# A change to a kernel

A Trainium2 kernel in raw Bass. Each change is traced through the code before it is run; then its result is given, and at the end why.

## The inputs

From the reference program:

~~~python
kernel_name = 'mk_gnn_resnorm_d2_gnn_r64_b9f274'
~~~

The reference program's inputs, by name, type and shape:

~~~text
x: float32 [100000, 128]
src: int32 [25000]
dst: int32 [25000]
edge_attr_3: float32 [25000, 3]
L0_gnn_W1: float32 [128, 131]
L0_gnn_b1: float32 [128]
L0_gnn_W2: float32 [128, 256]
L1_gnn_Wq: float32 [3, 128, 128]
L1_gnn_bq: float32 [3, 128]
L1_gnn_Wk: float32 [3, 128, 128]
L1_gnn_bk: float32 [3, 128]
L1_gnn_Wv: float32 [3, 128, 128]
L1_gnn_bv: float32 [3, 128]
L1_gnn_Ws: float32 [3, 128, 128]
L1_gnn_bs: float32 [3, 128]
~~~

## The kernel

This version passes the check below. Parts that the changes do not touch are left out, as marked.

~~~python
import numpy as np
import concourse.bass as bass
from concourse import mybir
from concourse.alu_op_type import AluOpType as ALU
from contextlib import ExitStack
FP32 = mybir.dt.float32
BF16 = mybir.dt.bfloat16
I32 = mybir.dt.int32
U8 = mybir.dt.uint8
ACT = mybir.ActivationFunctionType
N_NODES, N_EDGES, D = 100000, 25000, 128
P = 128
J = 4
T = P * J
NT = -(-N_EDGES // T)
# ... lines 16 to 18 left out
LAYERS = 3
DENSE_TILES = -(-N_NODES // T)
UNROLL = 4
# ... lines 22 to 27 stand in the diff
def gnn_program(nc, x, xsrc_idx, xdst_idx, slot_ids, dst_pad, wT, w1a, w1b, w2a, w2b,
                wqT, wkT, bq, wv, bv, ws, bs, bs_col, out):
    ctx = ExitStack()
    with ctx:
        def sb(name, shape, dt=FP32):
            return ctx.enter_context(nc.sbuf_tensor(name, shape, dt))
        def pb(name, shape=(P, 512), dt=FP32):
            return ctx.enter_context(nc.psum_tensor(name, list(shape), dt))
        def sem(name):
            return ctx.enter_context(nc.semaphore(name))
# ... lines 38 to 44 left out
        scat_d = nc.dram_tensor("scat_d", (NT, P, J), I32).ap()
        ord_d = nc.dram_tensor("ord_d", (1, NS), U8).ap()
        ident = sb("ident", [P, P])
        one = sb("one", [1, P])
        w1a_s, w2a_s, w2b_s = sb("w1a_s", [P, D]), sb("w2a_s", [P, D]), sb("w2b_s", [P, D])
# ... lines 50 to 59 stand in the diff
        endcol = sb("endcol", [P, NC])
# ... lines 61 to 71 left out
        xr = sb("xr", [P, 4, J, D])
        xT = sb("xT", [P, 2, T])
        yb = sb("yb", [P, J, D])
        x1 = sb("x1", [P, 4, J, D])
# ... lines 76 to 93 stand in the diff
        g2T = sb("g2T", [P, 2, T])
        rr = sb("rr", [P, 4, J, D])
        r1, r2 = rr[:, 0:2], rr[:, 2:4]
        mrow = sb("mrow", [P, 2, J, D])
        sel = sb("sel", [P, 2, J, P])
# ... lines 99 to 105 left out
        wqT_s, wkT_s = sb("wqT_s", [P, LAYERS, D]), sb("wkT_s", [P, LAYERS, D + 1])
        bq_s = sb("bq_s", [P, LAYERS])
        minus = sb("minus", [P, 800])
        lg = sb("lg", [P, 2, J])
# ... lines 110 to 125 stand in the diff
                step(i, i % UNROLL, lambda s, i=i: 0 <= i - s < NT)
            with eng.Fori(LO // UNROLL, HI // UNROLL) as r:
                for u in range(UNROLL):
                    step(r * UNROLL + u, u, lambda s: True)
            for i in range(HI, NT + SMAX):
                step(i, i % UNROLL, lambda s, i=i: 0 <= i - s < NT)
        def settle(eng):
            eng.sem_inc(s_passed, 1)
        def after(eng, chain, n):
            if not (isinstance(n, int) and n <= 0):
                eng.wait_ge(chain, n)
        def count(base, t, k=1):
            return t * k + (base + k)
        def slot_count(base, t, u, ring, by=16):
# ... lines 140 to 165 stand in the diff
                if on(4):
# ... lines 167 to 172 left out
            if on(1):
                t, k = i - 1, (u - 1) % 2
                pe.wait_ge(xT_r, count(b0, t))
# ... lines 176 to 191 stand in the diff
                    mm = nc.tensor.transpose(bank[2][:, j * P:(j + 1) * P], x1[:, k, j, :], ident[:, :])
                mm.then_inc(dC, 1)
            if on(3):
                t, k = i - 3, (u - 3) % 2
                pe.wait_ge(x1T_r, count(b0, t))
                pe.wait_ge(xT_r, count(b0, min(i, NT - 1) if isinstance(i, int) else i))
                if on(4) and not on(0):
                    pe.wait_ge(h1T_r, count(b0, t - 1))
                nc.tensor.matmul(bank[0][:, :], ws_s[:, 0, :], x1T[:, k, :], start=True, stop=True).then_inc(dD, 1)
# ... lines 201 to 220 stand in the diff
                t, k = i, u % 2
                act.wait_ge(dA, count(b0, t))
                if on(2):
                    act.wait_ge(dB, count(b0, t - 2))
# ... lines 225 to 237 left out
            if on(4):
                t, k = i - 4, (u - 4) % 2
                act.wait_ge(dE, count(b0, t))
# ... lines 241 to 305 stand in the diff
        m_out = [sem(f"m_out{k}") for k in range(4)]
        g_in = [sem(f"g_in{k}") for k in range(4)]
        f_in = [sem(f"f_in{k}") for k in range(2)]
# ... lines 309 to 311 left out
        s_e, s_a, s_v = ([sem(f"S_{w}{n}") for n in range(m)] for w, m in (("pe", 8), ("act", 7), ("dve", 1)))
# ... lines 313 to 315 left out
        t_out = [sem(f"t_out{k}") for k in range(2)]
        t_e, t_v = ([sem(f"T_{w}{n}") for n in range(3)] for w in ("pe", "dve"))
        t_a = sem("t_a")
        ai_in = [sem(f"ai_in{k}") for k in range(4)]
# ... lines 320 to 326 stand in the diff
        b_a = sem("b_a")
        bi_in = [sem(f"bi_in{k}") for k in range(4)]
        s_tail, s_row, s_crow, s_col, s_chain = (sem(n) for n in ("s_tail", "s_row", "s_crow", "s_col", "s_chain"))
        s_lt, s_exp, s_al, s_at, s_arg = (sem(n) for n in ("s_lt", "s_exp", "s_al", "s_at", "s_arg"))
        s_p0, s_p1, s_p2, s_ordout, s_ordin, s_scout = (sem(n) for n in ("s_p0", "s_p1", "s_p2", "s_ordout", "s_ordin", "s_scout"))
        s_prep, s_fixi, s_fixg, s_fixw, s_fd, s_fc, s_fo, s_wt = (sem(n) for n in (
            "s_prep", "s_fixi", "s_fixg", "s_fixw", "s_fd", "s_fc", "s_fo", "s_wt"))
# ... lines 334 to 340 stand in the diff
            for s, n in pairs:
# ... lines 342 to 348 stand in the diff
        def a_end(l):
            return ([(ah_out[k], in_slot(4, k, l + 1)) for k in range(4)]
                    + [(as_out[k], in_slot(2, k, l + 1)) for k in range(2)]
# ... lines 352 to 397 left out
        def over_chunks_pe(pe, q, kind, o):
# ... lines 399 to 410 left out
            for k in range(2):
                mm = nc.tensor.matmul(bank[7][0:HC, k:k + 1], crow[0:1, f + k * HC:f + (k + 1) * HC], one[0:1, 0:1],
                                      start=True, stop=True)
# ... lines 414 to 419 stand in the diff
                sp.dma_start(a[:, :], b).then_inc(s_w, 16)
            for a, b in ((ws_s, ws), (wv_s, wv), (wqT_s, wqT), (wkT_s, wkT)):
                sp.dma_start(a[:, :, :], b).then_inc(s_w, 16)
            sp.dma_start(bq_s[:, :], bq).then_inc(s_w, 16)
            sp.dma_start(bscol_s[:, :], bs_col).then_inc(s_w, 16)
            for a, shift in ((dp, 0), (di, 1), (dn, 2)):
# ... lines 426 to 437 stand in the diff
            sp.dma_start(bass.AP(ord_d.tensor, 0, [[P, HC], [HC * P, 2], [1, P]]), ordb[:, :, :]).then_inc(s_ordout, 16)
            sp.wait_ge(s_ordout, 16)
            sp.dma_start(ordrow[:, :], bass.AP(ord_d.tensor, 0, [[0, P], [1, NS]])).then_inc(s_ordin, 16)
# ... lines 441 to 492 left out
            def dst_step(i, u, on):
# ... lines 494 to 507 left out
                if on(1):
                    t, k = i - 1, (u - 1) % 2
                    k4 = (u - 1) % 4
                    sp.wait_ge(tg_in[k4], slot_count(0, t, k4, 4, 128))
# ... lines 512 to 520 stand in the diff
            pipeline(sp, dst_step)
# ... lines 522 to 533 left out
            for l in range(LAYERS):
                fix(l)
                def a_step(i, u, on, l=l):
# ... lines 537 to 550 left out
                    if on(1):
                        t, k = i - 1, (u - 1) % 4
                        sp.wait_ge(ag_in[k], slot_count(in_slot(4, k, l, 64), t, k, 4, 64))
                        settle(sp)
# ... lines 555 to 561 stand in the diff
                        node_store(sp, 3, i, u, on)
                pipeline(sp, a_step)
                wait_all(sp, a_end(l))
# ... lines 565 to 577 stand in the diff
                            sp.wait_ge(b_e[0], count(b0, t - 4))
                            if tail:
                                sp.wait_ge(b_v[2], (t - 4) * KT + (b0 + 2))
# ... lines 581 to 596 left out
        def _(gp):
# ... lines 598 to 630 left out
            def dst_step(i, u, on):
                if on(-1):
                    t, k = i + 1, (u + 1) % 4
                    k2 = (u + 1) % 2
# ... lines 635 to 649 left out
            for l in range(LAYERS):
# ... lines 651 to 654 left out
                def a_step(i, u, on, l=l):
                    if on(-1):
# ... lines 657 to 662 left out
                        for j in range(J):
                            gp.indirect_dma_start(er[:, k, j, 0:D], None, U[l],
                                                  bass.IndirectOffsetOnAxis(gi[:, k, j:j + 1], 0)).then_inc(ag_in[k], 16)
                pipeline(gp, a_step)
                wait_all(gp, a_end(l))
# ... lines 668 to 678 stand in the diff
                                              None, bounds_check=N_NODES - 1, oob_is_err=False).then_inc(s_fin[k2], 16)
            pipeline(gp, out_step)
            wait_all(gp, [(s_fin[k], in_slot(2, k, 1, 64)) for k in range(2)])
        @block.tensor
# ... lines 683 to 691 stand in the diff
                mm = nc.tensor.matmul(bank[6][0:1, n * HC:(n + 1) * HC], ccol[:, n:n + 1], ident[0:HC, 0:HC],
# ... lines 693 to 775 left out
            def dst_step(i, u, on):
# ... lines 777 to 785 left out
                if on(1):
                    t, k, k4 = i - 1, (u - 1) % 2, (u - 1) % 4
# ... lines 788 to 795 left out
                if on(2):
                    t, k = i - 2, u % 2
# ... lines 798 to 804 stand in the diff
                        mm = nc.tensor.matmul(bank[5][:, c], g1T[:, k, c], w2b_s[:, :], start=False, stop=True)
# ... lines 806 to 808 left out
            for l in range(LAYERS):
                b0 = l * NT
                def a_step(i, u, on, l=l, b0=b0):
                    if l == 0:
                        node_pe(pe, 3, i, u, on)
                    if on(1):
                        t, k, k4 = i - 1, (u - 1) % 2, (u - 1) % 4
# ... lines 816 to 823 left out
                    if on(2):
                        t, k = i - 2, u % 2
                        pe.wait_ge(a_a, count(b0, t))
# ... lines 827 to 841 stand in the diff
# ... lines 842 to 850 left out
                def b_step(i, u, on, l=l, b0=b0):
                    if on(1):
                        t, k, k4 = i - 1, (u - 1) % 2, (u - 1) % 4
# ... lines 854 to 873 left out
# ... lines 874 to 886 stand in the diff
                        act.wait_ge(s_e[2], count(0, i - 2))
                    nc.scalar.activation(eT[:, u % 2, :], bank[3][:, :], ACT.Copy).then_inc(s_a[0], 1)
                node_act(act, 1, i, u, on)
# ... lines 890 to 896 stand in the diff
                    if on(3):
                        act.wait_ge(S_out[0][k], slot_count(0, t - 2, k, 2))
                    nc.scalar.activation(mrow[:, k], chunk_rows(bank[4][:, :]), ACT.Relu).then_inc(s_a[1], 1)
# ... lines 900 to 921 left out
                if on(5):
                    t, k = i - 5, (u - 5) % 2
                    act.wait_ge(s_e[7], count(0, t))
                    if on(7):
                        act.wait_ge(S_out[3][k], slot_count(0, t - 2, k, 2))
                    nc.scalar.activation(r2[:, k], chunk_rows(bank[5][:, :]), ACT.Copy).then_inc(s_a[6], 1)
# ... lines 928 to 933 stand in the diff
                    if on(2):
                        act.wait_ge(t_e[2], count(0, i - 2))
                    nc.scalar.activation(eT[:, u % 2, :], bank[3][:, :], ACT.Copy).then_inc(t_a, 1)
# ... lines 937 to 957 stand in the diff
                nc.scalar.activation(va[:, :, :], va[:, :, :], ACT.Exp).then_inc(s_exp, 1)
                def b_step(i, u, on, l=l, b0=b0):
                    if on(2):
                        t, k = i - 2, u % 2
                        act.wait_ge(b_v[2], count(b0, t))
                        if on(4):
                            act.wait_ge(b_out[k], slot_count(in_slot(2, k, l), t - 2, k, 2))
                        nc.scalar.activation(e1[:, k], mrow[:, k], ACT.Relu).then_inc(b_a, 1)
                if l < LAYERS - 1:
# ... lines 967 to 985 stand in the diff
            link(nc.vector.tensor_scalar(notstart[:, :, :], va[:, :, :], -1.0, 1.0, ALU.mult, ALU.add))
            link(nc.vector.tensor_scalar(notlast[:, :, :], last[:, :, :], -1.0, 1.0, ALU.mult, ALU.add))
            link(nc.vector.tensor_scalar(nb[:, :, :], va[:, :, :], -BIG, None, ALU.mult))
# ... lines 989 to 995 left out
            link(nc.vector.reduce_max(ccol[:, 2:4], last[:, :, :], mybir.AxisListType.X))
            link(nc.vector.tensor_scalar(ccol[:, 2:4], ccol[:, 2:4], 0.0, None, ALU.is_equal))
            nc.vector.tensor_copy(va[:, :, :], last[:, :, :]).then_inc(s_p1, 1)
# ... lines 999 to 1010 stand in the diff
            nc.vector.tensor_copy(idx_all[:, :], bank[2][:, 0:NC]).then_inc(s_p2, 1)
            link(nc.vector.tensor_copy(nostart_row[:, :], bank[6][0:1, 0:NC]))
            link(nc.vector.tensor_copy(nolast_row[:, :], bank[6][0:1, NC:2 * NC]))
# ... lines 1014 to 1028 left out
            def src_step(i, u, on):
                node_dve1(dve, 1, i, u, on)
                if on(1):
# ... lines 1032 to 1048 stand in the diff
                if on(0):
# ... lines 1050 to 1053 left out
                if on(1):
# ... lines 1055 to 1060 left out
                    carry(dve, t, k, bank[4], t_v[1], t * 4)
                if on(2):
# ... lines 1063 to 1077 stand in the diff
            dve.wait_ge(s_fd, 16)
            nc.vector.tensor_scalar(alpha_c[:, :], slot_all[:, :], float(NS + 1), None, ALU.add).then_inc(s_fc, 1)
# ... lines 1080 to 1084 left out
            for l in range(LAYERS):
                b0 = l * NT
                def a_step(i, u, on, l=l, b0=b0):
# ... lines 1088 to 1093 left out
                    if on(2):
                        t, k = i - 2, u % 2
                        k4 = (u - 2) % 4
                        at = t * 5 + b0 * 5
# ... lines 1098 to 1100 left out
                        for j in range(J):
                            nc.vector.tensor_tensor_reduce(
                                out=junk[:, j, :], in0=bank[4 + j // 2][:, (j % 2) * (D + 1):(j % 2 + 1) * (D + 1)],
                                in1=er[:, k4, j, :], scale=float(D) ** -0.5, scalar=0.0, op0=ALU.mult, op1=ALU.add,
# ... lines 1105 to 1115 stand in the diff
                wait_all(dve, a_end(l))
# ... lines 1117 to 1132 left out
                def b_step(i, u, on, l=l, b0=b0):
                    tail = l == LAYERS - 1
# ... lines 1135 to 1146 left out
                    if on(2):
                        t, k, k4 = i - 2, u % 2, (u - 2) % 4
# ... lines 1149 to 1155 left out
                        else:
                            at = t * KT + b0
                            after(dve, b_v[2], at)
                            dve.wait_ge(rows_in[k4], slot_count(in_slot(4, k4, 2 + 3 * l), t, k4, 4, 48))
# ... lines 1160 to 1172 stand in the diff
    import numpy as _np
# ... lines 1174 to 1180 left out
    src, dst = get["src"], get["dst"]
# ... lines 1182 to 1213 left out
~~~

## The check

Each version is built for the chip and then run in the instruction-level simulator with its race detector on. The run must end, and the outputs must be finite and agree with the reference within bounds. A version can fail by a data race, a semaphore race, a deadlock, NaN or inf, wrong values, a read of memory that it has not written, or a refusal by the build. The simulator fills memory that was never written with NaN and refuses most reads of bytes that still belong to an earlier tile.

## Change 1, to the kernel above

~~~diff
--- before.py
+++ after.py
@@ -22,6 +22,10 @@
 SMIN, SMAX = -2, 8
 LO = SMAX
 HI = LO + UNROLL * ((NT + SMIN - LO) // UNROLL)
+SPLIT = 96
+SKIP_AT = LAYERS * (D + 1)
+LAST_AT = SKIP_AT + LAYERS * D
+NBIAS = LAST_AT + D
 BIG = 1.0e30
 EPS = 1e-5
 SKIP = 1.0e6
@@ -50,10 +54,9 @@
         w1b_s = sb("w1b_s", [4, D])
         ws_s, wv_s = sb("ws_s", [P, LAYERS, D]), sb("wv_s", [P, LAYERS, D])
         a_s = sb("a_s", [P, LAYERS, D + 1])
-        arow_s = sb("arow_s", [1, LAYERS, D + 1])
         bscol_s = sb("bscol_s", [P, LAYERS])
-        brow_s = sb("brow_s", [P, LAYERS, J, D])
-        b3row_s = sb("b3row_s", [P, J, D])
+        biases = sb("biases", [SPLIT, NBIAS], BF16)
+        parts = sb("parts", [SPLIT, P], BF16)
         ordrow = sb("ordrow", [P, NS], U8)
         firstm = sb("firstm", [P, NS], U8)
         ordcol = sb("ordcol", [P, NC])
@@ -76,18 +79,19 @@
         x1T = sb("x1T", [P, 2, T])
         h1T = sb("h1T", [P, 2, T])
         h2T = sb("h2T", [P, 2, T])
-        zb = sb("zb", [P, J, D])
+        zb = sb("zb", [P, 2, J, D])
         ob = sb("ob", [P, 2, J, D])
         stat = sb("stat", [P, 2, J, 6])
         mv = sb("mv", [P, 2, J, 2])
-        rs, ri = sb("rs", [P, 2, J]), sb("ri", [P, 2, J])
+        rs, ri = sb("rs", [P, 2, J]), sb("ri", [P, 2, 2, J])
+        fbias = sb("fbias", [P, 2, J])
         eps_s = sb("eps_s", [P, 1])
         gi = sb("gi", [P, 4, J], I32)
         gm = sb("gm", [P, 4, J], I32)
         slotv = sb("slotv", [P, 4, J])
         er = sb("er", [P, 4, J, D + 1])
         eT = sb("eT", [P, 2, T])
-        ey = sb("ey", [P, J, D])
+        ey = sb("ey", [P, 2, J, D])
         e1 = sb("e1", [P, 2, J, D])
         e1T = sb("e1T", [P, 2, T])
         g1T = sb("g1T", [P, 2, T])
@@ -110,16 +114,17 @@
         junk = sb("junk", [P, J, D + 1])
         estat = sb("estat", [P, J, 6])
         emv = sb("emv", [P, J, 2])
-        ers, eri = sb("ers", [P, J]), sb("eri", [P, J])
+        ers, eri, ebias = sb("ers", [P, J]), sb("eri", [P, 2, J]), sb("ebias", [P, 2, J])
         bank = [pb(f"bank{k}") for k in range(8)]
         s_w, s_b, s_seg, s_mapset, s_id, s_iota = (sem(n) for n in ("s_w", "s_b", "s_seg", "s_mapset", "s_id", "s_iota"))
         x_in = [sem(f"x_in{k}") for k in range(4)]
         o_out = [sem(f"o_out{k}") for k in range(2)]
         dA, dB, dC, dD, dE, dF = (sem(f"pe_d{n}") for n in "ABCDEF")
         xT_r, x1T_r, h1T_r, h2T_r = (sem(n) for n in ("xT_r", "x1T_r", "h1T_r", "h2T_r"))
-        sqB, sqF = sem("sqB"), sem("sqF")
-        cB, cF = sem("cB"), sem("cF")
-        KB, KF, KT = 5, 6, 6
+        cN = sem("cN")
+        sqN, oN = sem("sqN"), sem("oN")
+        KN, KT = 6, 6
+        Z, Y, X1 = 1, 2, 6
         block = ctx.enter_context(nc.Block())
         def pipeline(eng, step):
             for i in range(SMIN, LO):
@@ -140,26 +145,44 @@
             return (t - u) * (by // ring) + (base + by)
         def in_slot(ring, u, phases, by=16):
             return by * phases * len(range(u, NT, ring))
+        def bias_rows(at, n, copies):
+            return biases[:, at:at + n].unsqueeze(1).broadcast_to([SPLIT, copies, n])
         NODE_PHASES = DENSE_TILES // NT
         def node_row(ph, t):
             return (ph * NT + t) * T if not isinstance(t, int) else min((ph * NT + t) * T, N_NODES - T)
         def rows_of(a, r0):
             return a[bass.ds(r0, T), :].rearrange("(p j) f -> p j f", p=P)
+        def first_part(ph, t, step):
+            return t * KN + (ph * (NT + 4) * KN + step)
+        def last_part(ph, t, step):
+            return t * KN + ((ph * (NT + 4) + 4) * KN + step)
         def node_load(sp, ph, i, u, on):
             if on(-2):
                 t, k = i + 2, (u + 2) % 4
                 if not isinstance(t, int) or t >= 4:
-                    sp.wait_ge(cB, count(ph * NT * KB, t - 4, KB))
+                    sp.wait_ge(cN, first_part(ph, t - 4, Y))
                 sp.dma_start(xr[:, k], rows_of(x, node_row(ph, t))).then_inc(x_in[k], 16)
         def node_store(sp, ph, i, u, on):
-            if on(6):
-                t, k = i - 6, (u - 6) % 2
-                sp.wait_ge(cF, count(ph * NT * KF, t, KF))
+            if on(7):
+                t, k = i - 7, (u - 7) % 2
+                sp.wait_ge(oN, count(ph * NT, t))
                 if isinstance(t, int) and ph * NT + t == DENSE_TILES - 1:
                     sp.wait_ge(o_out[1 - k], in_slot(2, 1 - k, ph + 1))
                 sp.dma_start(rows_of(out, node_row(ph, t)), ob[:, k]).then_inc(o_out[k], 16)
         def node_pe(pe, ph, i, u, on):
             b0 = ph * NT
+            if on(5):
+                t, k = i - 5, (u - 5) % 2
+                pe.wait_ge(h2T_r, count(b0, t))
+                pe.wait_ge(x1T_r, count(b0, min(i - 3, NT - 1) if isinstance(i, int) else i - 3))
+                if on(6) and not on(3):
+                    pe.wait_ge(cN, last_part(ph, t - 1, Z))
+                nc.tensor.matmul(bank[2][:, :].rearrange("p (j f) -> p j f", j=J), parts[:, :],
+                                 bias_rows(LAST_AT, D, J), start=True, stop=False)
+                for j in range(J):
+                    mm = nc.tensor.matmul(bank[2][:, j * P:(j + 1) * P], h2T[:, k, j * P:(j + 1) * P], ws_s[:, 2, :],
+                                          start=False, stop=j == J - 1)
+                mm.then_inc(dF, 1)
             if on(0):
                 t, k = i, u % 4
                 pe.wait_ge(x_in[k], slot_count(in_slot(4, k, ph), t, k, 4))
@@ -176,16 +199,16 @@
                 if on(5):
                     pe.wait_ge(h2T_r, count(b0, i - 5))
                 elif on(2):
-                    pe.wait_ge(cB, (i - 2) * KB + b0 * KB + 1)
+                    pe.wait_ge(cN, first_part(ph, i - 2, Y))
                 for j in range(J):
                     mm = nc.tensor.matmul(bank[1][:, j * P:(j + 1) * P], xT[:, k, j * P:(j + 1) * P], w2a_s[:, :],
                                           start=True, stop=True)
                 mm.then_inc(dB, 1)
             if on(2):
                 t, k = i - 2, (u - 2) % 4
-                pe.wait_ge(cB, count(b0 * KB, t, KB))
-                if on(6):
-                    pe.wait_ge(cF, b0 * KF + (i - 6) * KF + 1)
+                pe.wait_ge(cN, first_part(ph, t, X1))
+                if on(5):
+                    pe.wait_ge(cN, last_part(ph, i - 5, Z))
                 elif on(3):
                     pe.wait_ge(x1T_r, count(b0, i - 3))
                 for j in range(J):
@@ -201,20 +224,10 @@
             if on(4):
                 t, k = i - 4, (u - 4) % 2
                 pe.wait_ge(h1T_r, count(b0, t))
-                pe.wait_ge(cB, (min(i - 1, NT - 1) if isinstance(i, int) else i - 1) * KB + (b0 * KB + 1))
+                pe.wait_ge(cN, first_part(ph, min(i - 1, NT - 1) if isinstance(i, int) else i - 1, Y))
                 if on(5) and not on(1):
                     pe.wait_ge(h2T_r, count(b0, t - 1))
                 nc.tensor.matmul(bank[1][:, :], ws_s[:, 1, :], h1T[:, k, :], start=True, stop=True).then_inc(dE, 1)
-            if on(5):
-                t, k = i - 5, (u - 5) % 2
-                pe.wait_ge(h2T_r, count(b0, t))
-                pe.wait_ge(x1T_r, count(b0, min(i - 2, NT - 1) if isinstance(i, int) else i - 2))
-                if on(6) and not on(2):
-                    pe.wait_ge(cF, b0 * KF + (t - 1) * KF + 1)
-                for j in range(J):
-                    mm = nc.tensor.matmul(bank[2][:, j * P:(j + 1) * P], h2T[:, k, j * P:(j + 1) * P], ws_s[:, 2, :],
-                                          start=True, stop=True)
-                mm.then_inc(dF, 1)
         def node_act(act, ph, i, u, on):
             b0 = ph * NT
             if on(0):
@@ -241,65 +254,78 @@
                 if on(6):
                     act.wait_ge(dF, count(b0, t - 2))
                 nc.scalar.activation(h2T[:, k, :], bank[1][:, :], ACT.Relu, bias=bscol_s[:, 1:2]).then_inc(h2T_r, 1)
-        def moments(dve, src, st, m, chain, at):
+        def node_out(act, ph, i, u, on):
+            if on(6):
+                t, k = i - 6, (u - 6) % 2
+                act.wait_ge(cN, last_part(ph, t, KN))
+                if on(8):
+                    act.wait_ge(o_out[k], slot_count(in_slot(2, k, ph), t - 2, k, 2))
+                for j in range(J):
+                    op = nc.scalar.activation(ob[:, k, j, :], zb[:, k, j, :], ACT.Identity,
+                                              scale=ri[:, (u - 1) % 2, 0, j:j + 1], bias=fbias[:, k, j:j + 1])
+                op.then_inc(oN, 1)
+        def moments(dve, rows, chain, at):
             dve.wait_ge(chain, at)
-            for j in range(J):
-                op = nc.vector.bn_stats(st[:, j, :], src[:, j, :])
+            for src, st, m in rows:
+                for j in range(J):
+                    op = nc.vector.bn_stats(st[:, j, :], src[:, j, :])
             op.then_inc(chain, 1)
             dve.wait_ge(chain, at + 1)
             settle(dve)
-            for j in range(J):
-                op = nc.vector.bn_aggr(m[:, j, :], st[:, j, :])
+            for src, st, m in rows:
+                for j in range(J):
+                    op = nc.vector.bn_aggr(m[:, j, :], st[:, j, :])
             op.then_inc(chain, 1)
-        def root(m, r, done):
-            nc.scalar.activation(r, m[:, :, 1], ACT.Sqrt, bias=eps_s[:, 0:1]).then_inc(done, 1)
-        def normalise(dve, src, dst, m, r, inv, chain, at):
-            nc.vector.reciprocal(inv, r).then_inc(chain, 1)
-            dve.wait_ge(chain, at + 1)
-            for j in range(J):
-                op = nc.vector.tensor_scalar(dst[:, j, :], src[:, j, :], m[:, j, 0:1], inv[:, j:j + 1],
-                                             ALU.subtract, ALU.mult)
-            op.then_inc(chain, 1)
+        def root(variance, r, done):
+            nc.scalar.activation(r, variance, ACT.Sqrt, bias=eps_s[:, 0:1]).then_inc(done, 1)
+        def minus_mean(out, m, inv):
+            return nc.vector.scalar_tensor_tensor(out, m[:, :, 0], -1.0, inv, ALU.mult, ALU.mult)
+        def halves(on):
+            return slice(0 if on(5) else 1, 2 if on(1) else 1)
         def node_sqrt(act, ph, i, u, on):
-            b0 = ph * NT
-            if on(1):
-                act.wait_ge(cB, (i - 1) * KB + (b0 * KB + 3))
-                root(mv[:, 1], rs[:, 1], sqB)
-            if on(5):
-                act.wait_ge(cF, (i - 5) * KF + (b0 * KF + 4))
-                root(mv[:, 0], rs[:, 0], sqF)
+            if on(1) or on(5):
+                act.wait_ge(cN, first_part(ph, i - 1, 4))
+                root(mv[:, halves(on), :, 1], rs[:, halves(on)], sqN)
         def node_dve1(dve, ph, i, u, on):
             b0 = ph * NT
-            if on(1):
-                t, k = i - 1, (u - 1) % 4
-                at = t * KB + b0 * KB
-                after(dve, cB, at)
-                dve.wait_ge(dB, count(b0, t))
-                nc.vector.scalar_tensor_tensor(yb[:, :, :], bank[1][:, :].rearrange("p (j f) -> p j f", j=J), 0.0,
-                                               xr[:, k], ALU.max, ALU.add).then_inc(cB, 1)
-                moments(dve, yb, stat[:, 1], mv[:, 1], cB, at + 1)
+            if not (on(1) or on(5)):
+                return
+            at = first_part(ph, i - 1, 0)
+            after(dve, cN, at)
+            rows = []
             if on(5):
                 t, k4, k2 = i - 5, (u - 5) % 4, (u - 5) % 2
-                at = t * KF + b0 * KF
-                after(dve, cF, at)
                 dve.wait_ge(dF, count(b0, t))
-                nc.vector.tensor_tensor(zb[:, :, :], bank[2][:, :].rearrange("p (j f) -> p j f", j=J),
-                                        x1[:, k4], ALU.add).then_inc(cF, 1)
-                dve.wait_ge(cF, at + 1)
-                nc.vector.tensor_tensor(zb[:, :, :], zb[:, :, :], b3row_s[:, :, :], ALU.add).then_inc(cF, 1)
-                moments(dve, zb, stat[:, 0], mv[:, 0], cF, at + 2)
+                if on(7):
+                    dve.wait_ge(oN, count(b0, t - 2))
+                nc.vector.tensor_tensor(zb[:, k2], bank[2][:, :].rearrange("p (j f) -> p j f", j=J),
+                                        x1[:, k4], ALU.add).then_inc(cN, 1)
+                rows.append((zb[:, k2], stat[:, 0], mv[:, 0]))
+            else:
+                dve.sem_inc(cN, 1)
+            if on(1):
+                dve.wait_ge(dB, count(b0, i - 1))
+                nc.vector.scalar_tensor_tensor(yb[:, :, :], bank[1][:, :].rearrange("p (j f) -> p j f", j=J), 0.0,
+                                               xr[:, (u - 1) % 4], ALU.max, ALU.add).then_inc(cN, 1)
+                rows.append((yb, stat[:, 1], mv[:, 1]))
+            else:
+                dve.wait_ge(cN, at + 1)
+                dve.sem_inc(cN, 1)
+            moments(dve, rows, cN, at + 2)
         def node_dve2(dve, ph, i, u, on):
-            b0 = ph * NT
+            if not (on(1) or on(5)):
+                return
+            at, r = first_part(ph, i - 1, 0), u % 2
+            dve.wait_ge(sqN, count(ph * (NT + 4), i - 1))
+            nc.vector.reciprocal(ri[:, r, halves(on)], rs[:, halves(on)]).then_inc(cN, 1)
+            dve.wait_ge(cN, at + 5)
+            if on(5):
+                op = minus_mean(fbias[:, (u - 5) % 2], mv[:, 0], ri[:, r, 0])
             if on(1):
-                t, k = i - 1, (u - 1) % 4
-                dve.wait_ge(sqB, count(b0, t))
-                normalise(dve, yb, x1[:, k], mv[:, 1], rs[:, 1], ri[:, 1], cB, t * KB + (b0 * KB + 3))
-            if on(5):
-                t, k2 = i - 5, (u - 5) % 2
-                dve.wait_ge(sqF, count(b0, t))
-                if on(7):
-                    dve.wait_ge(o_out[k2], slot_count(in_slot(2, k2, ph), t - 2, k2, 2))
-                normalise(dve, zb, ob[:, k2], mv[:, 0], rs[:, 0], ri[:, 0], cF, t * KF + (b0 * KF + 4))
+                for j in range(J):
+                    op = nc.vector.tensor_scalar(x1[:, (u - 1) % 4, j, :], yb[:, j, :], mv[:, 1, j, 0:1],
+                                                 ri[:, r, 1, j:j + 1], ALU.subtract, ALU.mult)
+            op.then_inc(cN, 1)
         def edge_rows(a, t, base=0):
             return a[bass.ds(t * T + base, T), :].rearrange("(j p) f -> p j f", p=P)
         i_in = [sem(f"i_in{k}") for k in range(4)]
@@ -320,7 +346,7 @@
         ag_in = [sem(f"ag_in{k}") for k in range(4)]
         ah_out = [sem(f"ah_out{k}") for k in range(4)]
         as_out = [sem(f"as_out{k}") for k in range(2)]
-        a_e, a_v = ([sem(f"A_{w}{n}") for n in range(3)] for w in ("pe", "dve"))
+        a_e, a_v = ([sem(f"A_{w}{n}") for n in range(m)] for w, m in (("pe", 3), ("dve", 2)))
         a_a = sem("a_a")
         b_out = [sem(f"b_out{k}") for k in range(2)]
         b_e, b_v = ([sem(f"B_{w}{n}") for n in range(m)] for w, m in (("pe", 2), ("dve", 3)))
@@ -334,7 +360,9 @@
         s_fin = [sem(f"s_fin{k}") for k in range(2)]
         s_vl = sem("s_vl")
         s_passed = sem("s_passed")
-        S_sq, T_sq, B_sq = sem("S_sq"), sem("T_sq"), sem("B_sq")
+        e_sq = sem("e_sq")
+        e_o = sem("e_o")
+        a_k = sem("a_k")
         def chunk_rows(v):
             return v.rearrange("p (j f) -> p j f", j=J)
         def wait_all(eng, pairs):
@@ -342,7 +370,7 @@
                 eng.wait_ge(s, n)
         def node_end(ph):
             return [(o_out[k], in_slot(2, k, ph + 1)) for k in range(2)]
-        prep_end = [(s_w, 160), (s_p0, 1), (s_prep, 1), (s_ordin, 16), (s_scout, 16), (s_mapset, 16)]
+        prep_end = [(s_w, 160), (s_p0, 2), (s_prep, 1), (s_ordin, 16), (s_scout, 16), (s_mapset, 16)]
         map_end = [(m_out[k], in_slot(4, k, 1, 64)) for k in range(4)] + node_end(0)
         src_end = [(q[k], in_slot(2, k, 1)) for q in S_out for k in range(2)] + node_end(1)
         dst_end = [(q[k], in_slot(2, k, 1)) for q in (t_out, f_out) for k in range(2)] + node_end(2)
@@ -414,6 +442,9 @@
             mm.then_inc(s_col, 1)
         def ends_view(shift):
             return bass.AP(dst_pad.tensor, shift, [[P, HC], [HC * P, 2], [1, P]])
+        bias_raw = sel.rearrange("p a j e -> p (a j e)")[0:SPLIT, 0:NBIAS]
+        bias_rest = rr.rearrange("p a j e -> p (a j e)")[0:SPLIT, 0:NBIAS]
+        bq_wide = x1[:, 0].rearrange("p j f -> p (j f)")[:, 0:LAYERS * SPLIT]
         @block.sync
         def _(sp):
             for a, b in ((w1a_s, w1a), (w1b_s, w1b), (w2a_s, w2a), (w2b_s, w2b)):
@@ -426,12 +457,8 @@
                 sp.dma_start(a[:, :, :], ends_view(shift)).then_inc(s_seg, 16)
             sp.dma_start(slot_all[:, :].rearrange("p (t j) -> p t j", j=J),
                          slot_ids.rearrange("t p j -> p t j")).then_inc(s_seg, 16)
-            for l in range(LAYERS):
-                for j in range(J):
-                    sp.dma_start(brow_s[:, l, j, :],
-                                 bass.AP(bs.tensor, l * D, [[0, P], [1, D]])).then_inc(s_b, 16)
-                    sp.dma_start(mrow[:, 0, j, :] if l == 0 else mrow[:, 1, j, :] if l == 1 else r1[:, 0, j, :],
-                                 bass.AP(bv.tensor, l * D, [[0, P], [1, D]])).then_inc(s_b, 16)
+            sp.dma_start(bias_raw[:, SKIP_AT:LAST_AT], bass.AP(bs.tensor, 0, [[0, SPLIT], [1, LAYERS * D]])).then_inc(s_b, 16)
+            sp.dma_start(bias_rest[:, 0:LAYERS * D], bass.AP(bv.tensor, 0, [[0, SPLIT], [1, LAYERS * D]])).then_inc(s_b, 16)
             sp.wait_ge(s_p0, 1)
             sp.dma_start(map_d.rearrange("(p n) o -> p (n o)", p=125), minus[0:125, :]).then_inc(s_mapset, 16)
             sp.wait_ge(s_p1, 1)
@@ -512,9 +539,9 @@
                     settle(sp)
                     sp.dma_start(found_d[bass.ds(t, 1)].rearrange("o p j -> p (o j)"), found[:, k, :]).then_inc(
                         f_out[k], 16)
-                if on(3):
-                    t, k = i - 3, (u - 3) % 2
-                    sp.wait_ge(t_v[2], count(0, t, 5))
+                if on(4):
+                    t, k = i - 4, u % 2
+                    sp.wait_ge(e_o, count(0, t))
                     settle(sp)
                     sp.dma_start(edge_rows(U[0], t), e1[:, k]).then_inc(t_out[k], 16)
                 node_store(sp, 2, i, u, on)
@@ -555,7 +582,7 @@
                         sp.dma_start(edge_rows(hs_d, t), er[:, k, :, 0:D]).then_inc(ah_out[k], 16)
                     if on(3):
                         t, k = i - 3, (u - 3) % 2
-                        sp.wait_ge(a_v[2], count(b0, t))
+                        sp.wait_ge(a_k, count(b0, t))
                         settle(sp)
                         sp.dma_start(edge_rows(skip_d, t), mrow[:, k]).then_inc(as_out[k], 16)
                     if l == 0:
@@ -565,13 +592,6 @@
                 def b_step(i, u, on, l=l):
                     b0 = l * NT
                     tail = l == LAYERS - 1
-                    if tail and on(-2):
-                        t, k = i + 2, (u + 2) % 4
-                        if not isinstance(t, int) or t >= 4:
-                            sp.wait_ge(s_fin[k % 2], slot_count(0, t - 4, k % 2, 2, 64))
-                            settle(sp)
-                        sp.dma_start(gi[:, k, :], scat_d[bass.ds(t, 1)].rearrange("o p j -> p (o j)")).then_inc(
-                            bi_in[k], 16)
                     if on(-2):
                         t, k = i + 2, (u + 2) % 4
                         if not isinstance(t, int) or t >= 4:
@@ -668,11 +688,11 @@
                 if l < LAYERS - 1:
                     wait_all(gp, b_end(l))
             def out_step(i, u, on):
-                if on(3):
-                    t, k = i - 3, (u - 3) % 4
-                    k2 = (u - 3) % 2
+                if on(4):
+                    t, k = i - 4, u % 4
+                    k2 = u % 2
                     gp.wait_ge(bi_in[k], slot_count(0, t, k, 4))
-                    gp.wait_ge(b_v[2], t * KT + ((LAYERS - 1) * NT + KT))
+                    gp.wait_ge(e_o, count(NT, t))
                     settle(gp)
                     for j in range(J):
                         gp.indirect_dma_start(out, bass.IndirectOffsetOnAxis(gi[:, k, j:j + 1], 0), e1[:, k2, j, :],
@@ -683,9 +703,11 @@
         def _(pe):
             pe.wait_ge(s_id, 5)
             pe.wait_ge(s_w, 160)
+            pe.wait_ge(s_p0, 2)
             for l in range(LAYERS):
                 nc.tensor.matmul(bank[l][:, 0:D + 1], wqT_s[:, l, :], wkT_s[:, l, :], start=True, stop=True)
-                mm = nc.tensor.matmul(bank[3 + l][0:1, 0:D + 1], bq_s[:, l:l + 1], wkT_s[:, l, :], start=True, stop=True)
+                mm = nc.tensor.matmul(bank[3 + l][0:SPLIT, 0:D + 1], bq_wide[:, l * SPLIT:(l + 1) * SPLIT], wkT_s[:, l, :],
+                                      start=True, stop=True)
             mm.then_inc(s_wt, 1)
             pe.wait_ge(s_p1, 1)
             for n in range(4):
@@ -798,7 +820,7 @@
                     pe.wait_ge(t_a, count(0, t))
                     pe.wait_ge(t_v[1], count(0, t, 4))
                     if on(3):
-                        pe.wait_ge(t_v[2], count(0, t - 1, 5))
+                        pe.wait_ge(t_v[2], (t - 1) * 5 + 1)
                     for j in range(J):
                         c = slice(j * P, (j + 1) * P)
                         nc.tensor.matmul(bank[5][:, c], eT[:, k, c], w2a_s[:, :], start=True, stop=False)
@@ -827,15 +849,20 @@
                         if on(3):
                             pe.wait_ge(a_v[0], count(b0 * 5, t - 1, 5) - 1)
                         for j in range(J):
-                            ps = bank[4 + j // 2][:, (j % 2) * (D + 1):(j % 2 + 1) * (D + 1)]
-                            nc.tensor.matmul(ps, eT[:, k, j * P:(j + 1) * P], a_s[:, l, :], start=True, stop=False)
-                            mm = nc.tensor.matmul(ps, one[0:1, :], arow_s[0:1, l, :], start=False, stop=True)
+                            ps = bank[4 + j // 2][:, 0:2 * (D + 1)].rearrange("p (j f) -> p j f", j=2)
+                            if j % 2 == 0:
+                                nc.tensor.matmul(ps, parts[:, :], bias_rows(l * (D + 1), D + 1, 2),
+                                                 start=True, stop=False)
+                            mm = nc.tensor.matmul(ps[:, j % 2, :], eT[:, k, j * P:(j + 1) * P], a_s[:, l, :],
+                                                  start=False, stop=j % 2 == 1)
                         mm.then_inc(a_e[1], 1)
                         if on(3):
-                            pe.wait_ge(a_v[2], count(b0, t - 1))
+                            pe.wait_ge(a_k, count(b0, t - 1))
+                        nc.tensor.matmul(chunk_rows(bank[6][:, :]), parts[:, :], bias_rows(SKIP_AT + l * D, D, J),
+                                         start=True, stop=False)
                         for j in range(J):
                             mm = nc.tensor.matmul(bank[6][:, j * P:(j + 1) * P], eT[:, k, j * P:(j + 1) * P],
-                                                  ws_s[:, l, :], start=True, stop=True)
+                                                  ws_s[:, l, :], start=False, stop=j == J - 1)
                         mm.then_inc(a_e[2], 1)
                 pipeline(pe, a_step)
                 wait_all(pe, a_end(l))
@@ -874,13 +901,20 @@
                 wait_all(pe, b_end(l))
         @block.scalar
         def _(act):
+            def edge_out(k):
+                for j in range(J):
+                    op = nc.scalar.activation(e1[:, k, j, :], ey[:, k, j, :], ACT.Identity,
+                                              scale=eri[:, k, j:j + 1], bias=ebias[:, k, j:j + 1])
+                op.then_inc(e_o, 1)
             wait_all(act, prep_end)
             def map_step(i, u, on):
+                node_out(act, 0, i, u, on)
                 node_act(act, 0, i, u, on)
                 node_sqrt(act, 0, i, u, on)
             pipeline(act, map_step)
             wait_all(act, map_end)
             def src_step(i, u, on):
+                node_out(act, 1, i, u, on)
                 if on(0):
                     act.wait_ge(s_e[0], count(0, i))
                     if on(2):
@@ -890,7 +924,7 @@
                 node_sqrt(act, 1, i, u, on)
                 if on(1):
                     act.wait_ge(s_v[0], (i - 1) * 5 + 3)
-                    root(emv, ers[:, :], S_sq)
+                    root(emv[:, :, 1], ers[:, :], e_sq)
                 if on(1):
                     t, k = i - 1, (u - 1) % 2
                     act.wait_ge(s_e[1], count(0, t))
@@ -928,6 +962,13 @@
             pipeline(act, src_step)
             wait_all(act, src_end)
             def dst_step(i, u, on):
+                if on(3):
+                    t, k = i - 3, (u - 3) % 2
+                    act.wait_ge(t_v[2], count(0, t, 5))
+                    if on(5):
+                        act.wait_ge(t_out[k], slot_count(0, t - 2, k, 2))
+                    edge_out(k)
+                node_out(act, 2, i, u, on)
                 node_act(act, 2, i, u, on)
                 if on(0):
                     act.wait_ge(t_e[0], count(0, i))
@@ -937,21 +978,29 @@
                 node_sqrt(act, 2, i, u, on)
                 if on(2):
                     act.wait_ge(t_v[2], (i - 2) * 5 + 3)
-                    root(emv, ers[:, :], T_sq)
+                    root(emv[:, :, 1], ers[:, :], e_sq)
             pipeline(act, dst_step)
             wait_all(act, dst_end)
             for l in range(LAYERS):
                 b0 = l * NT
                 def a_step(i, u, on, l=l, b0=b0):
                     if l == 0:
+                        node_out(act, 3, i, u, on)
                         node_act(act, 3, i, u, on)
-                        node_sqrt(act, 3, i, u, on)
                     if on(1):
                         t, k = i - 1, (u - 1) % 2
                         act.wait_ge(a_e[0], count(b0, t))
                         if on(3):
                             act.wait_ge(a_e[2], count(b0, t - 2))
                         nc.scalar.activation(eT[:, k, :], bank[3][:, :], ACT.Copy).then_inc(a_a, 1)
+                    if l == 0:
+                        node_sqrt(act, 3, i, u, on)
+                    if on(2):
+                        t, k = i - 2, u % 2
+                        act.wait_ge(a_e[2], count(b0, t))
+                        if on(4):
+                            act.wait_ge(as_out[k], slot_count(in_slot(2, k, l), t - 2, k, 2))
+                        nc.scalar.activation(mrow[:, k], chunk_rows(bank[6][:, :]), ACT.Copy).then_inc(a_k, 1)
                 pipeline(act, a_step)
                 wait_all(act, a_end(l))
                 act.wait_ge(s_arg, l + 1)
@@ -967,19 +1016,41 @@
                     pipeline(act, b_step)
                     wait_all(act, b_end(l))
             def out_step(i, u, on):
+                if on(1):
+                    t, k = i - 1, (u - 1) % 4
+                    if not isinstance(t, int) or t >= 4:
+                        act.wait_ge(s_fin[k % 2], slot_count(0, t - 4, k % 2, 2, 64))
+                        settle(act)
+                    act.dma_start(gi[:, k, :], scat_d[bass.ds(t, 1)].rearrange("o p j -> p (o j)")).then_inc(bi_in[k], 16)
+                if on(3):
+                    t, k = i - 3, (u - 3) % 2
+                    act.wait_ge(b_v[2], t * KT + ((LAYERS - 1) * NT + KT))
+                    if on(5):
+                        act.wait_ge(s_fin[k], slot_count(0, t - 2, k, 2, 64))
+                    edge_out(k)
                 if on(2):
                     act.wait_ge(b_v[2], (i - 2) * KT + ((LAYERS - 1) * NT + 4))
-                    root(emv, ers[:, :], B_sq)
+                    root(emv[:, :, 1], ers[:, :], e_sq)
             pipeline(act, out_step)
         @block.vector
         def _(dve):
-            steps = [0]
+            steps = [1]
             def link(op):
                 steps[0] += 1
                 op.then_inc(s_vl, 1)
                 dve.wait_ge(s_vl, steps[0])
             nc.vector.memset(eps_s[:, :], EPS)
             nc.vector.memset(minus[:, :], -1.0).then_inc(s_p0, 1)
+            nc.vector.memset(parts[:, :], 0.0).then_inc(s_vl, 1)
+            dve.wait_ge(s_vl, 1)
+            for k in range(0, SPLIT, 32):
+                nc.vector.memset(parts[k:k + 1, :], 1.0)
+            dve.wait_ge(s_w, 160)
+            dve.wait_ge(s_p0, 1)
+            for l in range(LAYERS):
+                op = nc.vector.tensor_scalar(bq_wide[:, l * SPLIT:(l + 1) * SPLIT], minus[:, 0:SPLIT], 0.0, bq_s[:, l:l + 1],
+                                             ALU.mult, ALU.add)
+            op.then_inc(s_p0, 1)
             dve.wait_ge(s_seg, 64)
             link(nc.vector.tensor_tensor(va[:, :, :], di[:, :, :], dp[:, :, :], ALU.not_equal))
             link(nc.vector.tensor_tensor(last[:, :, :], di[:, :, :], dn[:, :, :], ALU.not_equal))
@@ -999,12 +1070,18 @@
             dve.wait_ge(s_wt, 1)
             for l in range(LAYERS):
                 nc.vector.tensor_copy(a_s[:, l, :], bank[l][:, 0:D + 1])
-                op = nc.vector.tensor_copy(arow_s[0:1, l, :], bank[3 + l][0:1, 0:D + 1])
+                op = nc.vector.tensor_copy(bias_raw[:, l * (D + 1):(l + 1) * (D + 1)], bank[3 + l][0:SPLIT, 0:D + 1])
             op.then_inc(s_wt, 1)
-            dve.wait_ge(s_b, 16 * 2 * LAYERS * J)
-            link(nc.vector.tensor_copy(b3row_s[:, :, :], brow_s[:, LAYERS - 1]))
-            for l, b in enumerate((mrow[:, 0], mrow[:, 1], r1[:, 0])):
-                link(nc.vector.tensor_tensor(brow_s[:, l], brow_s[:, l], b, ALU.add))
+            dve.wait_ge(s_b, 32)
+            link(nc.vector.tensor_copy(bias_raw[:, LAST_AT:], bias_raw[:, LAST_AT - D:LAST_AT]))
+            link(nc.vector.tensor_tensor(bias_raw[:, SKIP_AT:LAST_AT], bias_raw[:, SKIP_AT:LAST_AT],
+                                         bias_rest[:, 0:LAYERS * D], ALU.add))
+            link(nc.vector.tensor_copy(biases[:, :], bias_raw))
+            link(nc.vector.tensor_tensor(bias_rest, bias_raw, biases[:, :], ALU.subtract))
+            nc.vector.tensor_copy(biases[32:64, :], bias_rest[32:64, :])
+            link(nc.vector.tensor_copy(biases[64:96, :], bias_rest[64:96, :]))
+            link(nc.vector.tensor_tensor(bias_raw[64:96, :], bias_rest[64:96, :], biases[64:96, :], ALU.subtract))
+            link(nc.vector.tensor_copy(biases[64:96, :], bias_raw[64:96, :]))
             dve.wait_ge(s_wt, 3)
             link(nc.vector.tensor_copy(ordcol[:, :], bank[0][:, 0:NC]))
             link(nc.vector.tensor_copy(endcol[:, :], bank[1][:, 0:NC]))
@@ -1032,17 +1109,22 @@
                     t = i - 1
                     after(dve, s_v[0], t * 5)
                     dve.wait_ge(s_e[2], count(0, t))
-                    nc.vector.scalar_tensor_tensor(ey[:, :, :], chunk_rows(bank[5][:, :]), 0.0, er[:, (u - 1) % 4, :, 0:D],
+                    nc.vector.scalar_tensor_tensor(ey[:, 0], chunk_rows(bank[5][:, :]), 0.0, er[:, (u - 1) % 4, :, 0:D],
                                                    ALU.max, ALU.add).then_inc(s_v[0], 1)
-                    moments(dve, ey, estat, emv, s_v[0], t * 5 + 1)
+                    moments(dve, [(ey[:, 0], estat, emv)], s_v[0], t * 5 + 1)
                 node_dve2(dve, 1, i, u, on)
                 if on(1):
                     t, k = i - 1, (u - 1) % 2
-                    dve.wait_ge(S_sq, count(0, t))
+                    dve.wait_ge(e_sq, count(0, t))
                     if on(3):
                         dve.wait_ge(S_out[1][k], slot_count(0, t - 2, k, 2))
                         dve.wait_ge(s_e[3], count(0, t - 2))
-                    normalise(dve, ey, e1[:, k], emv, ers[:, :], eri[:, :], s_v[0], t * 5 + 3)
+                    nc.vector.reciprocal(eri[:, 0], ers[:, :]).then_inc(s_v[0], 1)
+                    dve.wait_ge(s_v[0], t * 5 + 4)
+                    for j in range(J):
+                        op = nc.vector.tensor_scalar(e1[:, k, j, :], ey[:, 0, j, :], emv[:, j, 0:1], eri[:, 0, j:j + 1],
+                                                     ALU.subtract, ALU.mult)
+                    op.then_inc(s_v[0], 1)
             pipeline(dve, src_step)
             wait_all(dve, src_end)
             def dst_step(i, u, on):
@@ -1063,15 +1145,15 @@
                     t, k = i - 2, u % 2
                     after(dve, t_v[2], t * 5)
                     dve.wait_ge(t_e[2], count(0, t))
-                    nc.vector.scalar_tensor_tensor(ey[:, :, :], chunk_rows(bank[5][:, :]), 0.0, er[:, (u - 2) % 4, :, 0:D],
+                    if on(4):
+                        dve.wait_ge(e_o, count(0, t - 2))
+                    nc.vector.scalar_tensor_tensor(ey[:, k], chunk_rows(bank[5][:, :]), 0.0, er[:, (u - 2) % 4, :, 0:D],
                                                    ALU.max, ALU.add).then_inc(t_v[2], 1)
-                    moments(dve, ey, estat, emv, t_v[2], t * 5 + 1)
-                if on(2):
-                    t, k = i - 2, u % 2
-                    dve.wait_ge(T_sq, count(0, t))
-                    if on(4):
-                        dve.wait_ge(t_out[k], slot_count(0, t - 2, k, 2))
-                    normalise(dve, ey, e1[:, k], emv, ers[:, :], eri[:, :], t_v[2], t * 5 + 3)
+                    moments(dve, [(ey[:, k], estat, emv)], t_v[2], t * 5 + 1)
+                    dve.wait_ge(e_sq, count(NT, t))
+                    nc.vector.reciprocal(eri[:, k], ers[:, :]).then_inc(t_v[2], 1)
+                    dve.wait_ge(t_v[2], t * 5 + 4)
+                    minus_mean(ebias[:, k], emv, eri[:, k]).then_inc(t_v[2], 1)
                 node_dve2(dve, 2, i, u, on)
             pipeline(dve, dst_step)
             wait_all(dve, dst_end)
@@ -1105,11 +1187,6 @@
                                 accum_out=lg[:, k, j:j + 1]).then_inc(a_v[0], 1)
                         dve.wait_ge(a_v[0], at + 4)
                         nc.vector.tensor_copy(logit_c[:, bass.ds(t * J, J)], lg[:, k, :]).then_inc(a_v[0], 1)
-                        dve.wait_ge(a_e[2], count(b0, t))
-                        if on(4):
-                            dve.wait_ge(as_out[k], slot_count(in_slot(2, k, l), t - 2, k, 2))
-                        nc.vector.tensor_tensor(mrow[:, k], chunk_rows(bank[6][:, :]), brow_s[:, l], ALU.add).then_inc(
-                            a_v[2], 1)
                     if l == 0:
                         node_dve2(dve, 3, i, u, on)
                 pipeline(dve, a_step)
@@ -1160,13 +1237,14 @@
                             nc.vector.tensor_tensor(mrow[:, 0], chunk_rows(bank[4][:, :]), xr[:, k4], ALU.add).then_inc(
                                 b_v[2], 1)
                             dve.wait_ge(b_v[2], at + 1)
-                            nc.vector.tensor_tensor(ey[:, :, :], mrow[:, 0], x1[:, k4], ALU.add).then_inc(b_v[2], 1)
                             if on(4):
-                                dve.wait_ge(s_fin[k], slot_count(0, t - 2, k, 2, 64))
-                            dve.wait_ge(b_v[2], at + 2)
-                            moments(dve, ey, estat, emv, b_v[2], at + 2)
-                            dve.wait_ge(B_sq, count(0, t))
-                            normalise(dve, ey, e1[:, k], emv, ers[:, :], eri[:, :], b_v[2], at + 4)
+                                dve.wait_ge(e_o, count(NT, t - 2))
+                            nc.vector.tensor_tensor(ey[:, k], mrow[:, 0], x1[:, k4], ALU.add).then_inc(b_v[2], 1)
+                            moments(dve, [(ey[:, k], estat, emv)], b_v[2], at + 2)
+                            dve.wait_ge(e_sq, count(2 * NT, t))
+                            nc.vector.reciprocal(eri[:, k], ers[:, :]).then_inc(b_v[2], 1)
+                            dve.wait_ge(b_v[2], at + 5)
+                            minus_mean(ebias[:, k], emv, eri[:, k]).then_inc(b_v[2], 1)
                 pipeline(dve, b_step)
                 wait_all(dve, b_end(l))
 def kernel(**inputs):
~~~

### Trace

**Step 1, the hunks in order.**
1. Constants: SPLIT=96, SKIP_AT=387, LAST_AT=771, NBIAS=899.
2. `arow_s`, `brow_s`, `b3row_s` go; bf16 `biases` [96,899] and `parts` [96,128] come.
3. `zb`, `ey` and `ri` are doubled; `fbias` is new.
4. `eri` is doubled and `ebias` is new. `cN`, `sqN`, `oN` replace `cB/cF/sqB/sqF`. KN=6.
5. `node_load` waits on Y and `node_store` moves to on(7). In `node_pe` the last matmul moves to the front, with a bias matmul into bank 2.
6. PE waits are rewritten for banks 1 and 2.
7. `node_out` on ACT, merged `moments`, `node_sqrt`, `node_dve1` and `node_dve2`.
8. `a_v` shrinks to 2; `e_sq`, `e_o`, `a_k` are added; `prep_end` takes s_p0 2.
9. Prep scratch: `bias_raw` in sel, `bias_rest` in rr, `bq_wide` in x1; SP loads with s_b.
10. SP dst store moves to on(4), SP skip store waits on `a_k`, the `gi` load leaves SP, gp scatter moves to on(4).
11. PE prep, the dst bank 5 wait, and the a_step banks 4, 5 and 6.
12. ACT `edge_out`, the skip copy, and `gi` loads in out_step.
13. DVE prep, src, dst, a and b steps.

**Step 2, trip counts.** NT=49, LO=8, HI=44. Plain trips are -2..7 and 44..56; the Fori covers 8..43. on(7) reaches i=55 and on(8) reaches i=56, both inside the pipeline. All `on` values are true at i=8, which is right even for on(8).

**Step 3, does `cN` count six every step?** Steps with on(1) or on(5) are i=1..53, that is 53 = NT+4 with no gap. At i=1, ph 0: at=0, `sem_inc` gives 1, the stt 2, bn_stats 3, bn_aggr 4, reciprocal 5, tensor_scalar 6. At i=20: at=114, the zb add gives 115, yb 116, then 120. At i=53: the zb add 313, a wait on 313, `sem_inc` 314, final 318. Phase 1 starts at 53*6=318. `last_part(t)` is (t+4)*6, matching i=t+5. The sequencer-only `sem_inc` comes either after `after(dve, cN, at)` or after `wait_ge(cN, at + 1)`, so it cannot overtake a pending engine increment. The zb add and the stt increment without a wait on `cN` between them, but VectorE is strict FIFO, so Z precedes Y.

**Step 4, can bank 2 be overwritten early?** At step i the F group follows the x1 transposes of tile i-3, issued at step i-1. `x1T_r` is waited to min(i-3, 48). The previous F result (tile i-6) was cleared by step i-1's `last_part(ph, i - 5, Z)`. At i=52 and 53 on(3) is false and the explicit wait on `last_part(ph, t - 1, Z)` stands in. The transposes at step i then wait Z of tile i-5, which needs dF and `oN`. Bank 2 is ordered.

**Step 5, bank 1.** E at step i waits Y of min(i-1,48); B waits `h2T_r` of i-5. At i=50 tile 48's Y was done at step 49. Both accesses are closed.

**Step 6, node buffers.** The x1 slot (u-1)%4 equals (u-5)%4. The zb add reads it at at+1 and the new x1 is written after at+5, on the same engine. PE's transposes of it precede dF. For `ri[r]`, node_out at step i reads the half written at i-1, and the rewrite comes at i+1, where `oN` count(i-6) has been waited under on(7). The same wait covers `fbias` and `zb`. `ob` is guarded by on(8) and `o_out`. `xr` is released at Y; that stt waited dB, which follows the PE transposes of the same tile.

**Step 7, does a cycle form among PE, ACT and DVE?** At i=20: PE F needs h2T 15 (ACT step 19). DVE needs dF 15 and oN 13 (ACT step 19), then dB 19. PE C needs X1 of tile 18 (DVE step 19) and Z of step 20. ACT node_out needs DVE step 19; node_act needs dC, dD, dE; sqrt needs cN +4. DVE dve2 needs that sqrt. Nothing points forward.

**Step 8, are the bias values right?** SP writes 384 columns of bs at 387..770, and bv into bias_rest. DVE writes 0..386 from banks 3..5, rows 0..95, with M=96 from `bq_wide` (288 of 512 columns; -1*0+bq = bq). The copy to 771.. is taken before bv is added, so it holds bs layer 2, as b3 did. The bf16 high part goes to all rows, the remainder to rows 32..95, and the third part to rows 64..95. `parts` has ones at rows 0, 32 and 64, so each term is summed once. Every row of `biases` is finite. Each dependent pair has a `link` wait between; the unlinked copy to rows 32:64 is followed by a linked one.

**Step 9, prep counts.** `s_w` has ten DMAs, 160, issued before SP waits on `s_p0`. s_p0 reaches 1 by the memset and 2 by bq_wide; PE waits 2. `steps` begins at 1 to match the parts memset. `s_b` is 32 for two DMAs. Any other prep uses of sel, rr and x1 would lie in lines left out.

**Step 10, the PSUM groups.** The bias matmul with start=True covers 2×129=258 or 512 fp32 columns, within one bank. The Trainium skill's PSUM page says a start clears the bank's bits and later matmuls without it add where bits are set. Only the bias matmul starts, so the slices accumulate on it. Operands of each matmul share a dtype; K=96 starts at partition 0.

**Step 11, a_step.** ACT copies bank 6 to mrow after `a_e[2]`, with as_out for t-2. PE waits `a_k` t-1 and SP stores after `a_k` t. ACT step 20 needs PE step 20, which needs a_a 18 and a_k 17, both from ACT step 19. Visible uses of `a_v[2]` are gone.

**Step 12, dst edges.** t_v[2] still gains 5. `ey[k]`, `eri[k]` and `ebias[k]` are reused after `e_o` of t-2. PE frees bank 5 at +1, its sole VectorE read. ACT waits `t_out` of t-2 before `e1[k]`; SP stores that tile one step earlier, after an older e_o. `e_sq` bases 0, NT and 2NT match the three users.

**Step 13, out_step.** b_v[2] gains mrow 1, ey 2, moments 3 and 4, reciprocal 5, minus_mean 6 = KT. ACT loads gi tile i-1 after s_fin of i-5; gp scatters that at step i-1 after e_o from ACT step i-2. gp's k=u%4 equals (u-4)%4. A DMA from ACT is HWDGE and is allowed. gi's previous readers finished before `a_end`.

**Step 14, operands and space.** ACT takes [P,1] fp32 scale and bias. DVE adds use at most one PSUM input. SBUF loses 8708 bytes and gains about 6260, so it shrinks.

**Step 15, weighing.** No fault was found. The riskiest new access is ACT's read of `zb` and `ri` in `node_out` against the DVE rewrite; `dve.wait_ge(oN, count(b0, t - 2))` closes it. What stays open is unseen prep use of sel, rr or x1, and the builder's acceptance of the broadcast bias operand. The forecast is a pass.

Verdict before the run: it passes the check (chance of passing: 80 in 100).

### Result

The version passed the check.

## Why change 1 passed

A near version failed with a semaphore race:

~~~text
SemaphoreRace: PE (I-6005) waits for semaphore $122 cN >= 295, which can be met by DVE (I-15225) (incremented it to 295) and also by DVE (I-15226) (incremented it to 296): on hardware the wait may pass after either.
~~~

From that version to this one:

~~~diff
--- before.py
+++ after.py
@@ -310,4 +310,5 @@
                 rows.append((yb, stat[:, 1], mv[:, 1]))
             else:
+                dve.wait_ge(cN, at + 1)
                 dve.sem_inc(cN, 1)
             moments(dve, rows, cN, at + 2)
~~~

The weakest place is the tail of each node phase, steps i=50 to 53, where `on(5)` holds and `on(1)` does not. The zb add on DVE raises `cN` to at+1 when it completes. The else branch then raises it to at+2 with `dve.sem_inc(cN, 1)`. The PSUM page says a sequencer instruction waits only for earlier instructions to be dispatched, not completed, so only `dve.wait_ge(cN, at + 1)` keeps the `sem_inc` behind the add.

The near version lacks that line. At phase 0, i=50, `first_part(ph, 49, 0)` gives at=294, so the add reaches 295 and the `sem_inc` 296, the two increments the message names. On PE, `pe.wait_ge(cN, last_part(ph, i - 5, Z))` asks for (45+4)*6+1 = 295. That is likely the named wait, since the message prints no source line. Had the `sem_inc` landed first, the x1 transposes could have overwritten bank 2 while DVE still read it; that outcome was not run.

In full steps both increments come from engine instructions in one FIFO. In the head steps `after(dve, cN, at)` precedes the `sem_inc`. The deciding rule is that an increment which a wait did not count, but which can meet it in place of one that it counted, must be ordered after that wait or after the increments that it counted; the message names two increments, either of which can meet the wait.

On a chip. No chip run of this version is shown, and a pass in the simulator leaves that open.

The trace in hindsight. The forecast was right. Step 3 decided it: it counted `cN` through i=53 (at=312, add 313, `sem_inc` 314, final 318) and named `wait_ge(cN, at + 1)` as what stops the `sem_inc` overtaking the add. Step 14 is false in "SBUF loses 8708 bytes": `arow_s` 1548, `brow_s` 6144 and `b3row_s` 2048 make 9740; the gain of about 6260 recounts to 6262, so space still shrinks. Step 15 ranked the `oN` wait on `zb` as the riskiest access; the near run points to the `cN` tail. Steps 9 and 13 leaned on left-out lines for scratch use and the earlier readers of `gi`. The pass settles, for the simulator only, the unseen use of sel, rr and x1; the build, which is part of the check, settles the builder's acceptance of the broadcast bias operand.

To carry over. When separate chains are merged into one counting semaphore and a skipped stage is filled with a bare `sem_inc`, check each head and tail step for a wait or an explicit drain that puts that `sem_inc` behind the engine instruction whose increment comes just before it, or for an order that puts it after every wait that did not count it.
